# A change to a kernel

A Trainium2 kernel in raw Bass. Each change is traced through the code before it is run; then its result is given, and at the end why.

## The reference

~~~python
import numpy as np
import jax
import jax.numpy as jnp
def _softmax(x, axis=-1):
    return jax.nn.softmax(x, axis=axis)
def _gelu(x):
    return jax.nn.gelu(x, approximate=True)
def _silu(x):
    return jax.nn.silu(x)
def _sigmoid(x):
    return jax.nn.sigmoid(x)
def _layernorm(x, axis=-1, eps=1e-05):
    m = jnp.mean(x, axis=axis, keepdims=True)
    v = jnp.var(x, axis=axis, keepdims=True)
    return (x - m) / jnp.sqrt(v + eps)
def _scatter_add(tgt, idx, src, axis=0):
    return tgt.at[idx].add(src)
def _segment_sum(src, seg, n):
    return jax.ops.segment_sum(src, seg, n)
kernel_name = 'mk_gnn_ffn_d1_gnn_r8_159abd'
def setup_inputs(seed: int=0):
    np.random.seed(seed)
    _w = jnp.asarray
    def _rec_inputs():
        import jax
        import jax.numpy as jnp
        _gk = jax.random.key(seed)
        x = -0.0003713 + 1 * jax.random.normal(jax.random.fold_in(_gk, 1), (6250, 256), jnp.float32)
        src = jax.random.randint(jax.random.fold_in(_gk, 2), (200000,), 0, 6250, jnp.int32)
        dst = jax.random.randint(jax.random.fold_in(_gk, 3), (200000,), 0, 6250, jnp.int32)
        _o = jnp.argsort(dst, stable=True)
        src = src[_o]
        dst = dst[_o]
        return (x, src, dst)
    x, src, dst = _rec_inputs()
    def _L0_gnn_setup():
        import jax, jax.numpy as jnp
        import numpy as np
        N_NODES = 6250
        N_EDGES = 100000
        DIM = 256
        N_LAYERS = 3
        LN_EPS = 1e-05
        def _gcn_norm(edge_index, n_nodes, dtype):
            row, col = (edge_index[0], edge_index[1])
            loop = jnp.arange(n_nodes, dtype=edge_index.dtype)
            row = jnp.concatenate([row, loop])
            col = jnp.concatenate([col, loop])
            deg = jax.ops.segment_sum(jnp.ones(row.shape[0], dtype=dtype), col, num_segments=n_nodes)
            dinv = jnp.where(deg > 0, jax.lax.rsqrt(deg), 0.0)
            norm = dinv[row] * dinv[col]
            return (row, col, norm)
        key = jax.random.key(seed)
        ks = jax.random.split(key, 6)
        x = jax.random.normal(ks[0], (N_NODES, DIM), dtype=jnp.float32)
        edge_index = jax.random.randint(ks[1], (2, N_EDGES), 0, N_NODES, dtype=jnp.int64)
        W = jax.random.normal(ks[2], (N_LAYERS, DIM, DIM), dtype=jnp.float32) * (1.0 / np.sqrt(DIM))
        b = jax.random.normal(ks[3], (N_LAYERS, DIM), dtype=jnp.float32) * 0.02
        gamma = jnp.ones((N_LAYERS, DIM), dtype=jnp.float32)
        beta = jnp.zeros((N_LAYERS, DIM), dtype=jnp.float32)
        return {'x': x, 'W': W, 'b': b, 'gamma': gamma, 'beta': beta, 'edge_index': edge_index}
    _L0_gnn_all = _L0_gnn_setup()
    _L0_gnn_in = {k: v for k, v in _L0_gnn_all.items() if k in ('W', 'b', 'gamma', 'beta')}
    del _L0_gnn_all
    def _L0_ffn_setup():
        import jax, jax.numpy as jnp
        import numpy as np
        C = 256
        EPS = 1e-05
        N_ITERS = 30
        def _layernorm(x, w, bias):
            mu = jnp.mean(x, axis=-1, keepdims=True)
            var = jnp.mean(jnp.square(x - mu), axis=-1, keepdims=True)
            return (x - mu) * jax.lax.rsqrt(var + EPS) * w + bias
        key = jax.random.key(seed)
        kx, kw, kb, klw, klb = jax.random.split(key, 5)
        x = jax.random.normal(kx, (8, 256, C), dtype=jnp.float32)
        bound = 1.0 / np.sqrt(C)
        W = jax.random.uniform(kw, (C, C), minval=-bound, maxval=bound, dtype=jnp.float32)
        b = jax.random.uniform(kb, (C,), minval=-bound, maxval=bound, dtype=jnp.float32)
        ln_w = jnp.ones((C,), dtype=jnp.float32)
        ln_b = jnp.zeros((C,), dtype=jnp.float32)
        return {'x': x, 'ln_w': ln_w, 'ln_b': ln_b, 'W': W, 'b': b}
    _L0_ffn_all = _L0_ffn_setup()
    _L0_ffn_in = {k: v for k, v in _L0_ffn_all.items() if k in ('ln_w', 'ln_b', 'W', 'b')}
    del _L0_ffn_all
    return {'x': x, 'src': src, 'dst': dst, 'L0_gnn_W': _L0_gnn_in['W'], 'L0_gnn_b': _L0_gnn_in['b'], 'L0_gnn_gamma': _L0_gnn_in['gamma'], 'L0_gnn_beta': _L0_gnn_in['beta'], 'L0_ffn_ln_w': _L0_ffn_in['ln_w'], 'L0_ffn_ln_b': _L0_ffn_in['ln_b'], 'L0_ffn_W': _L0_ffn_in['W'], 'L0_ffn_b': _L0_ffn_in['b']}
def reference(x, src, dst, L0_gnn_W, L0_gnn_b, L0_gnn_gamma, L0_gnn_beta, L0_ffn_ln_w, L0_ffn_ln_b, L0_ffn_W, L0_ffn_b):
    import jax
    import jax.numpy as jnp
    def _L0_gnn_ref(x, W, b, gamma, beta, edge_index):
        import jax, jax.numpy as jnp
        import numpy as np
        N_NODES = 6250
        N_EDGES = 100000
        DIM = 256
        N_LAYERS = 3
        LN_EPS = 1e-05
        def _gcn_norm(edge_index, n_nodes, dtype):
            row, col = (edge_index[0], edge_index[1])
            loop = jnp.arange(n_nodes, dtype=edge_index.dtype)
            row = jnp.concatenate([row, loop])
            col = jnp.concatenate([col, loop])
            deg = jax.ops.segment_sum(jnp.ones(row.shape[0], dtype=dtype), col, num_segments=n_nodes)
            dinv = jnp.where(deg > 0, jax.lax.rsqrt(deg), 0.0)
            norm = dinv[row] * dinv[col]
            return (row, col, norm)
        n = x.shape[0]
        row, col, norm = _gcn_norm(edge_index, n, x.dtype)
        for i in range(N_LAYERS):
            h = x @ W[i]
            msg = h[row] * norm[:, None]
            h = jax.ops.segment_sum(msg, col, num_segments=n) + b[i]
            mu = jnp.mean(h, axis=-1, keepdims=True)
            var = jnp.mean((h - mu) ** 2, axis=-1, keepdims=True)
            h = (h - mu) * jax.lax.rsqrt(var + LN_EPS) * gamma[i] + beta[i]
            x = jax.nn.relu(h)
        return x
    def _L0_ffn_ref(x, ln_w, ln_b, W, b):
        import jax, jax.numpy as jnp
        import numpy as np
        C = 256
        EPS = 1e-05
        N_ITERS = 30
        def _layernorm(x, w, bias):
            mu = jnp.mean(x, axis=-1, keepdims=True)
            var = jnp.mean(jnp.square(x - mu), axis=-1, keepdims=True)
            return (x - mu) * jax.lax.rsqrt(var + EPS) * w + bias
        def step(h, _):
            h = h + 0.01 * jnp.tanh(h)
            h = h * jax.nn.sigmoid(h)
            h = _layernorm(h, ln_w, ln_b)
            h = jnp.einsum('bsc,dc->bsd', h, W) + b
            return (h, None)
        x, _ = jax.lax.scan(step, x, None, length=N_ITERS)
        return x
    edge_index = jnp.stack([src, dst])
    x = x + _L0_gnn_ref(_layernorm(x, axis=-1), L0_gnn_W, L0_gnn_b, L0_gnn_gamma, L0_gnn_beta, edge_index)
    x = x + _L0_ffn_ref(_layernorm(x, axis=-1)[None], L0_ffn_ln_w, L0_ffn_ln_b, L0_ffn_W, L0_ffn_b)[0]
    return x
_drawn_inputs = setup_inputs
def setup_inputs(seed=0):
    import zlib
    import numpy as np
    out = dict(_drawn_inputs(seed))
    spreads = {'L0_gnn_gamma': (1.0, 0.2),
     'L0_gnn_beta': (0.0, 0.1),
     'L0_ffn_ln_w': (1.0, 0.2),
     'L0_ffn_ln_b': (0.0, 0.1)}
    factors = {}
    for name, (base, spread) in spreads.items():
        noise = np.random.default_rng([zlib.crc32(name.encode()), seed]).standard_normal(out[name].shape)
        drawn = base * np.exp(spread * noise) if base else spread * noise
        out[name] = jnp.asarray(drawn.astype(out[name].dtype))
    for name, factor in factors.items():
        out[name] = (out[name] * factor).astype(out[name].dtype)
    return out
~~~

## The kernel

This version passes the check below. Parts that the changes do not touch are left out, as marked.

~~~python
import concourse.bass as bass
from concourse import mybir
from contextlib import ExitStack, nullcontext
P = 128
F32 = mybir.dt.float32
BF16 = mybir.dt.bfloat16
F16 = mybir.dt.float16
I32 = mybir.dt.int32
ALU = mybir.AluOpType
ACT = mybir.ActivationFunctionType
AX = mybir.AxisListType
EPS = 1e-5
RES_SCALE = 0.01
# ... lines 14 to 21 stand in the diff
    assert depth % unroll == 0
    body = (slots - depth) // unroll
    for k in range(depth):
        stage(k, k % unroll)
    with eng.Fori(0, body) as m:
        for u in range(unroll):
            stage(m * unroll + (depth + u), u)
    for k in range(depth + body * unroll, slots + depth):
        stage(k, k % unroll)
def build_gnn_ffn(nc, x, src, dst, gnn_w, gnn_b, gnn_gamma, gnn_beta, ffn_ln_w, ffn_ln_b, ffn_w, ffn_b, out):
    N, D = x.shape
    E = src.shape[0]
    L = gnn_w.shape[0]
    KC = D // P
    T = -(-N // P)
    LAST = N - (T - 1) * P
    CB = -(-E // (P * P))
    CH = CB * P
    FULL_CB = E // (P * P)
    FULL_ROWS = (E - FULL_CB * P * P) // P
    REST = E % P
    G = T // TS
# ... lines 44 to 52 stand in the diff
        def sem(name):
            return root.enter_context(nc.semaphore(name))
        def sb(stack, name, shape, dt=F32):
            return stack.enter_context(nc.sbuf_tensor(name, shape, dt))
        def ps(stack, name, shape, dt=F32):
            return stack.enter_context(nc.psum_tensor(name, shape, dt))
        def dram(name, shape, dt):
            return nc.dram_tensor(name, shape, dt, kind="Internal").ap()
        def row(buf, t):
            return buf[:, bass.ds(t, 1), :].rearrange("p a d -> p (a d)")
# ... lines 63 to 76 left out
        count_tab = dram("count_tab", [T, P, T * P], F16)
        range_tab = dram("range_tab", [T, 2], F32)
        h_tab = dram("h_tab", [T * P, D], F32)
        gnn = root.enter_context(ExitStack())
        dinv = sb(gnn, "dinv", [P, T])
        degs = sb(gnn, "degs", [P, T])
        scale_up = sb(gnn, "scale_up", [P, L, T])
        scale_down = sb(gnn, "scale_down", [P, L, T])
# ... lines 85 to 90 stand in the diff
        half_tile = sb(gnn, "half_tile", [P, 2, L])
        ones_f = sb(gnn, "ones_f", [P, P])
        stats6 = sb(gnn, "stats6", [P, T, 6])
        w_gnn = sb(gnn, "w_gnn", [P, L, KC, D])
        cols2 = sb(gnn, "cols2", [P, L, 2, KC])
        rows3 = sb(gnn, "rows3", [P, L, 3, D])
        x_loaded, edges_loaded, params_loaded = sem("x_loaded"), sem("edges_loaded"), sem("params_loaded")
        pad_set, const_set = sem("pad_set"), sem("const_set")
        part_done, key_done, minmax_done, tabs_stored = sem("part_done"), sem("key_done"), sem("minmax_done"), sem("tabs_stored")
        stat_done, base_made = sem("stat_done"), sem("base_made")
        thr_loaded, most_loaded, find, idx_made, rows_got, start_stored, start_loaded = (
            sem(s) for s in ("thr_loaded", "most_loaded", "find", "idx_made", "rows_got", "start_stored", "start_loaded"))
        bound, bound_pe, bound_pool = sem("bound"), sem("bound_pe"), sem("bound_pool")
        starts = sb(gnn, "starts", [1, W_ALL], I32)
        with ExitStack() as ph:
# ... lines 106 to 114 left out
            w_base = sb(ph, "w_base", [T, WPT])
            with nc.Block() as block:
# ... lines 117 to 156 left out
                                act.dma_start(cols2[:, i, j, :],
                                              v[i, :].rearrange("(k p) -> p k", p=P)).then_inc(params_loaded, 16)
                    act.wait_ge(params_loaded, 16 * 6 * L)
                @block.gpsimd
                def _(pool):
                    g = nc.gpsimd
                    g.iota(w_base[:, :], [[WIN, WPT]], base=0, channel_multiplier=P,
# ... lines 164 to 169 stand in the diff
                    g.memset(half_tile[:, :, :], 0.5)
                    g.memset(ones_h[:, :], 1.0)
                    g.memset(ones_f[:, :], 1.0)
                    g.memset(ident[:, :], 0.0).then_inc(const_set, 1)
                    pool.wait_ge(const_set, 1)
                    g.affine_select(out=ident[:, :], in_=ident[:, :], compare_op=ALU.not_equal, fill=1.0,
                                    base=0, pattern=[[-1, P]], channel_multiplier=1).then_inc(const_set, 1)
# ... lines 177 to 179 left out
                def _(dve):
# ... lines 181 to 196 left out
                    v.scalar_tensor_tensor(keys[:, :, :, 0], dst_f[:, :, :], float(T), tile_f[:, :, :],
# ... lines 198 to 201 left out
        with ExitStack() as ph:
            most = sb(ph, "most", [P, CH])
            junk = sb(ph, "junk", [P, CH])
            thr = sb(ph, "thr", [WP, WG])
            whole = sb(ph, "whole", [WP, WG])
            rest = sb(ph, "rest", [WP, WG])
            start_f = sb(ph, "start_f", [WP, WG])
            idx = sb(ph, "idx", [WP, WG], I32)
            start_i = sb(ph, "start_i", [WP, WG], I32)
            got = sb(ph, "got", [WP, WG, P])
# ... lines 212 to 217 left out
            wsum_ps = ps(ph, "wsum_ps", [P, L])
            with nc.Block() as block:
                @block.sync
                def _(sp):
                    sp.dma_start(most[0:WP, :], most_tab.rearrange("b p -> (b p)").partition_broadcast(WP)).then_inc(most_loaded, 16)
# ... lines 223 to 241 left out
                def _(dve):
# ... lines 243 to 245 left out
                    for g in range(WG):
                        if g >= 1:
                            dve.wait_ge(find, g)
                        v.tensor_scalar(junk[0:WP, :], most[0:WP, :], thr[:, g:g + 1], None, ALU.is_lt, ALU.add,
# ... lines 250 to 275 left out
                    link(v.memset(xnorm[:, 0:1], float(D) ** 0.5))
                    link(v.scalar_tensor_tensor(xnorm[:, 1:L], gmax[:, 0:L - 1], float(D) ** 0.5, norm[:, 1, 0:L - 1],
# ... lines 278 to 282 left out
                    for g in range(WG):
                        dve.wait_ge(rows_got, 16 * WG)
                        dve.wait_ge(find, WG + g)
                        v.tensor_scalar(junk[0:WP, 0:P], got[:, g, :], thr[:, g:g + 1], None, ALU.is_lt, ALU.add,
                                        accum_out=rest[:, g:g + 1]).then_inc(find, 1)
                    dve.wait_ge(find, 2 * WG)
                    v.scalar_tensor_tensor(start_f[:, :], whole[:, :], float(P), rest[:, :], ALU.mult, ALU.add).then_inc(find, 1)
                    dve.wait_ge(find, 2 * WG + 1)
                    v.tensor_copy(start_i[:, :], start_f[:, :]).then_inc(find, 1)
                    dve.wait_ge(find, 2 * WG + 2)
# ... lines 293 to 311 stand in the diff
                def late(t, n):
                    return not isinstance(t, int) or t >= n
                @block.sync
                def _(sp):
# ... lines 316 to 322 stand in the diff
                                             key_tab[bass.ds(e0, WC * P), :].rearrange("(p c) k -> p (c k)", c=WC))\
                                  .then_inc(ev_loaded[u], 16)
                    pipeline(sp, T, 2, 2, stage)
                    sp.wait_ge(strip_stored[0], 16 * ((T + 1) // 2))
                    sp.wait_ge(strip_stored[1], 16 * (T // 2))
                @block.vector
                def _(dve):
                    v = nc.vector
                    v.tensor_scalar(first_key[:, :], iota_row[:, 0:WPT], float(WIN * T), None, ALU.mult).then_inc(base_ch, 1)
                    def stage(k, u):
# ... lines 333 to 356 stand in the diff
                            last = nc.tensor.matmul(deg_ps[u][:, 0:1], strip[:, u, s, :], ones_h[:, :], start=s == 0, stop=s == T - 1)
# ... lines 358 to 373 stand in the diff
                    pipeline(pe, T, 4, 2, stage)
                @block.scalar
                def _(act):
                    def deg_copy(t, u):
                        act.wait_ge(deg_made, t + 1)
# ... lines 379 to 397 stand in the diff
                            deg_copy(k - 1, 1 - u)
                    pipeline(act, T, 2, 2, stage)
        total_made, total_done, flag_made, flag_checked = (sem(s) for s in ("total_made", "total_done", "flag_made", "flag_checked"))
        with ExitStack() as ph:
            part_sum = sb(ph, "part_sum", [P, 1])
            total_ps = ps(ph, "total_ps", [P, 1])
            with nc.Block() as block:
                @block.vector
                def _(dve):
                    nc.vector.tensor_reduce(part_sum[:, :], degs[:, :], AX.X, ALU.add).then_inc(total_made, 1)
                    dve.wait_ge(total_done, 1)
                    nc.vector.tensor_scalar(flag[:, :], total_ps[0:1, :], float(E), None, ALU.is_equal).then_inc(flag_made, 1)
# ... lines 410 to 415 left out
        h_stack = gnn.enter_context(ExitStack())
        h_split = sb(h_stack, "h_split", [P, T, 2 * D], F16)
        strips = sb(h_stack, "strips", [P, RING, T * P], F16)
        half_strip = T * P // 2
        assert CH <= half_strip
# ... lines 421 to 424 left out
        g_loaded, g_turned, g_out, split_done, onehots_ready, onehots_used, deg_done = (
            sem(s) for s in ("g_loaded", "g_turned", "g_out", "split_done", "onehots_ready", "onehots_used", "deg_done"))
        rows_loaded, rng, tab_stored, tab_loaded, cnt_ready, kdown_set = (
            sem(s) for s in ("rows_loaded", "rng", "tab_stored", "tab_loaded", "cnt_ready", "kdown_set"))
        with ExitStack() as ph:
# ... lines 430 to 434 left out
            zero_h = sb(ph, "zero_h", [P, P], F16)
            hot_row = sb(ph, "hot_row", [P, U, P], F16)
            hot_tile = sb(ph, "hot_tile", [P, U, T], F16)
            tr = [ps(ph, f"tr{i}", [P, 512]) for i in range(2)]
            deg_ps = ps(ph, "gdeg_ps", [P, T])
            with nc.Block() as block:
# ... lines 441 to 466 left out
                def _(dve):
                    v = nc.vector
                    with dve.If(counted(dve) == 0):
# ... lines 470 to 485 left out
                        def chunks(it, first):
                            for u in range(U):
                                k = it * U + u
                                if not first:
                                    dve.wait_ge(onehots_used, (it - 1) * U + u + 1)
                                v.tensor_scalar(hot_row[:, u, :], iota_h[:, 0:P], row_f[:, bass.ds(k, 1)], None, ALU.is_equal)
                                v.tensor_scalar(hot_tile[:, u, :], iota_h[:, 0:T], tile_f[:, bass.ds(k, 1)], None,
                                                ALU.is_equal).then_inc(onehots_ready, 1)
                        chunks(0, True)
                        with dve.Fori(1, CH // U) as it:
                            chunks(it, False)
                        dve.wait_ge(deg_done, 1)
                        v.tensor_copy(degs[:, :], deg_ps[:, :]).then_inc(split_done, 1)
        with ExitStack() as ph:
# ... lines 500 to 510 left out
            with nc.Block() as block:
# ... lines 512 to 522 left out
                def _(pool):
                    with pool.If(counted(pool) == 0):
                        nc.gpsimd.iota(kup, [[1, CH]], base=1, channel_multiplier=0,
                                       allow_small_or_imprecise_dtypes=True)
                        nc.gpsimd.iota(kdown, [[-1, CH]], base=CH, channel_multiplier=0,
                                       allow_small_or_imprecise_dtypes=True).then_inc(kdown_set, 1)
                @block.vector
                def _(dve):
# ... lines 531 to 536 left out
                    with dve.If(counted(dve) == 0):
                        v.tensor_scalar(thr[:, 0:1], iota_part[:, :], float(P), None, ALU.mult)
                        link(v.tensor_scalar(thr[:, 1:2], iota_part[:, :], float(P), float(P - 1), ALU.mult, ALU.add))
# ... lines 540 to 545 left out
                        link(v.tensor_scalar(pair[:, 0:1], ends[:, 0:1], -1.0, float(CH), ALU.mult, ALU.add))
                        link(v.tensor_tensor(ends[:, 2:3], ends[:, 1:2], pair[:, 0:1], ALU.subtract))
# ... lines 548 to 551 left out
                        link(v.tensor_tensor(tab_f[:, :, 0], cum[:, :], line[:, :, 1], ALU.subtract))
# ... lines 553 to 556 left out
        deg1_made, dinv_made = sem("deg1_made"), sem("dinv_made")
# ... lines 558 to 569 left out
        stat_steps, stat_steps_only, rstd_ready = sem("stat_steps"), sem("stat_steps_only"), sem("rstd_ready")
        def only(eng, always):
            return nullcontext() if always else eng.If(counted(eng) == 0)
        def rstd_of_rows(name, turn, always=True):
            small, base = stat_steps if always else stat_steps_only, 7 * turn
            with ExitStack() as ph:
                half = sb(ph, f"{name}_half", [P, T])
                with nc.Block() as block:
                    @block.vector
                    def _(dve):
                        with only(dve, always):
                            v = nc.vector
                            v.tensor_tensor(mv[:, :, 0], stats6[:, :, 1], stats6[:, :, 4], ALU.add).then_inc(small, 1)
                            v.tensor_tensor(half[:, :], stats6[:, :, 1], stats6[:, :, 4], ALU.subtract).then_inc(small, 1)
                            v.tensor_tensor(mv[:, :, 1], stats6[:, :, 2], stats6[:, :, 5], ALU.add).then_inc(small, 1)
                            dve.wait_ge(small, base + 3)
# ... lines 586 to 588 left out
                            dve.wait_ge(small, base + 6)
                            v.tensor_tensor(mv[:, :, 1], mv[:, :, 1], half[:, :], ALU.add).then_inc(small, 1)
                    @block.gpsimd
                    def _(pool):
                        with only(pool, always):
                            pool.wait_ge(small, base + 7)
                            nc.gpsimd.tensor_tensor(rstd[:, :], mv[:, :, 1], neg_half[:, :], ALU.pow).then_inc(rstd_ready, 1)
        def layer_input(dve, i, t, xr, dch, base):
            v = nc.vector
            tt = bass.ds(t, 1)
            v.tensor_scalar(xr, row(state, t), mv[:, tt, 0:1].rearrange("p a c -> p (a c)"), rstd[:, tt],
                            ALU.subtract, ALU.mult).then_inc(dch, 1)
            if i > 0:
                dve.wait_ge(dch, base + 1)
                v.tensor_tensor(xr, xr, rows3[:, i - 1, 1, :], ALU.mult).then_inc(dch, 1)
                dve.wait_ge(dch, base + 2)
                v.tensor_tensor(xr, xr, rows3[:, i - 1, 2, :], ALU.add).then_inc(dch, 1)
                dve.wait_ge(dch, base + 3)
                v.tensor_scalar(xr, xr, 0.0, None, ALU.max).then_inc(dch, 1)
        xr_made, y_made = sem("xr_made"), sem("y_made")
        x_made, x_turned, xt_copied, prod, hi_made, lo_made, dch = (
            sem(s) for s in ("x_made", "x_turned", "xt_copied", "prod", "hi_made", "lo_made", "input_steps"))
        def layer_product(i, always=True):
# ... lines 612 to 615 left out
            with ExitStack() as ph:
                xr = sb(ph, f"{nm}_xr", [P, 2, D])
                xt = sb(ph, f"{nm}_xt", [P, 2, KC, P])
                xt_ps = ps(ph, f"{nm}_xt_ps", [P, 2, 512])
                h_ps = ps(ph, f"{nm}_h_ps", [P, 2, 512])
                with nc.Block() as block:
                    def is_tile(t):
                        return not isinstance(t, int) or 0 <= t < T
                    def late(t, n):
                        return not isinstance(t, int) or t >= n
                    @block.vector
                    def _(dve):
                        with only(dve, always):
                            def stage(k, u):
                                if is_tile(k):
# ... lines 631 to 636 left out
                                if is_tile(t) and late(k, 2):
                                    dve.wait_ge(hi_made, b + t + 1)
                                    nc.vector.scalar_tensor_tensor(row(h_split, t)[:, D:2 * D], h_ps[:, u, 0:D],
                                                                   scale_up[:, i, bass.ds(t, 1)], row(h_split, t)[:, 0:D],
                                                                   ALU.mult, ALU.subtract).then_inc(lo_made, 1)
                            pipeline(dve, T, 2, 2, stage)
                    @block.tensor
                    def _(pe):
                        with only(pe, always):
                            def stage(k, u):
                                if is_tile(k):
# ... lines 648 to 650 left out
                                    for c in range(KC):
                                        last = nc.tensor.transpose(xt_ps[:, u, c * P:(c + 1) * P],
                                                                   xr[:, u, c * P:(c + 1) * P], ident[:, :])
                                    last.then_inc(x_turned, 1)
                                t = k - 1
                                if is_tile(t):
# ... lines 657 to 659 left out
                                    for c in range(KC):
                                        last = nc.tensor.matmul(h_ps[:, 1 - u, 0:D], xt[:, 1 - u, c, :], w_gnn[:, i, c, :],
                                                                start=c == 0, stop=c == KC - 1)
                                    last.then_inc(prod, 1)
                            pipeline(pe, T, 4, 2, stage)
                    @block.scalar
                    def _(act):
                        with only(act, always):
                            def stage(k, u):
                                if is_tile(k):
# ... lines 670 to 672 left out
                                    nc.scalar.activation(xt[:, u, :, :].rearrange("p c n -> p (c n)"), xt_ps[:, u, 0:D],
                                                         ACT.Copy).then_inc(xt_copied, 1)
# ... lines 675 to 685 left out
        def counted_layers():
            h_ab = (h_split[:, :, :], state[:, :, :].bitcast(F16))
            c_loaded = [sem(f"c_loaded{r}") for r in range(RING)]
            strip_done, low_out, both, biased, seen, stat_ch, tile_rstd = (
                sem(s) for s in ("strip_done", "low_out", "both", "biased", "seen", "stat_ch", "tile_rstd"))
            x_in_loaded = [sem(f"x_in_loaded{u}") for u in range(2)]
            y_ch = sem("y_ch")
            loads = [len(range(r, T, RING)) for r in range(RING)]
            DEPTH = 4
            with ExitStack() as ph:
# ... lines 696 to 704 left out
                def is_tile(t):
                    return not isinstance(t, int) or 0 <= t < T
# ... lines 707 to 712 left out
                with nc.Block() as block:
# ... lines 714 to 725 left out
                    def _(pe):
                        with pe.If(counted(pe) == 1):
                            for i in range(L):
                                h_in = h_ab[i % 2]
                                def stage(k, r):
                                    if is_tile(k):
# ... lines 732 to 734 left out
                                        for s in range(T):
                                            last = nc.tensor.matmul(acc[r][:, :], strips[:, r, s * P:(s + 1) * P],
                                                                    h_in[:, s, :], start=False, stop=s == T - 1)
                                        last.then_inc(strip_done, 1)
# ... lines 739 to 741 left out
                                    if is_tile(t):
                                        pe.wait_ge(xr_made, i * T + t + 1)
                                        await_slot(pe, xt_copied, n, t, 2)
                                        for c in range(KC):
                                            last = nc.tensor.transpose(xt_ps[:, u, c * P:(c + 1) * P],
                                                                       xr[:, u, c * P:(c + 1) * P], ident[:, :])
                                        last.then_inc(x_turned, 1)
                                    t, u = k - 2, r % 2
                                    if is_tile(t):
                                        pe.wait_ge(xt_copied, n * T + t + 1)
                                        await_slot(pe, lo_made, n, t, 2)
                                        for c in range(KC):
                                            last = nc.tensor.matmul(h_ps[:, u, 0:D], xt[:, u, c, :], w_gnn[:, n, c, :],
                                                                    start=c == 0, stop=c == KC - 1)
                                        last.then_inc(prod, 1)
# ... lines 757 to 761 left out
                    def _(act):
                        with act.If(counted(act) == 1):
                            for i in range(L):
                                h_out = h_ab[(i + 1) % 2]
                                def stage(k, r):
# ... lines 767 to 775 left out
                                    if is_tile(k):
                                        act.wait_ge(strip_done, i * T + k + 1)
                                        await_slot(act, both, i, k, 2)
                                        nc.scalar.activation(low[:, r % 2, :], acc[r][:, D:2 * D], ACT.Copy).then_inc(low_out, 1)
# ... lines 780 to 782 left out
                                    if is_tile(t):
                                        act.wait_ge(x_turned, n * T + t + 1)
                                        await_slot(act, prod, n, t, 2)
                                        for c in range(KC):
                                            last = nc.scalar.activation(xt[:, u, c, :], xt_ps[:, u, c * P:(c + 1) * P],
                                                                        ACT.Relu, scale=cols2[:, i, 0, c:c + 1],
                                                                        bias=cols2[:, i, 1, c:c + 1])
                                        last.then_inc(xt_copied, 1)
# ... lines 791 to 797 left out
                    def _(dve):
                        v = nc.vector
                        def statistics(base, t):
                            dve.wait_ge(stat_ch, base + 1)
                            v.tensor_tensor(tiny[:, 0:1], stat(t, 1), stat(t, 4), ALU.subtract).then_inc(stat_ch, 1)
                            v.scalar_tensor_tensor(tiny[:, 1:2], stat(t, 2), D * EPS, stat(t, 5), ALU.add, ALU.add)\
                             .then_inc(stat_ch, 1)
                            dve.wait_ge(stat_ch, base + 3)
# ... lines 806 to 809 left out
                            dve.wait_ge(stat_ch, base + 5)
                            v.scalar_tensor_tensor(variance(t), tiny[:, 1:2], 1.0 / D, tiny[:, 2:3], ALU.mult, ALU.add)\
                             .then_inc(stat_ch, 1)
                        with dve.If(counted(dve) == 1):
                            for i in range(L):
                                h_out = h_ab[(i + 1) % 2]
                                def stage(k, r):
                                    u = r % 2
                                    if is_tile(k):
# ... lines 819 to 831 left out
                                        v.tensor_scalar(xr[:, u, :], total[:, u, :], mean(k), rstd[:, bass.ds(k, 1)],
                                                        ALU.subtract, ALU.mult).then_inc(xr_made, 1)
# ... lines 834 to 846 left out
                                    if i < L - 1 and is_tile(t):
                                        dve.wait_ge(hi_made, n * T + t + 1)
                                        v.scalar_tensor_tensor(row(h_out, t)[:, D:2 * D], h_ps[:, u, 0:D],
                                                               scale_up[:, n, bass.ds(t, 1)], row(h_out, t)[:, 0:D],
                                                               ALU.mult, ALU.subtract).then_inc(lo_made, 1)
# ... lines 852 to 862 left out
        def layer_sum(i):
            nm = f"l{i}s"
            whole_made, h_stored, idx_ready, idx_seen, rows_ready, hot_ready, summed, free, iota_set, g_biased = (
                sem(f"{nm}_{s}") for s in ("whole", "h_stored", "idx", "idx_seen", "rows", "hot", "summed", "free", "iota", "g_biased"))
            with ExitStack() as ph:
# ... lines 868 to 884 left out
                with nc.Block() as block:
# ... lines 886 to 901 left out
                    def _(dve):
                        v = nc.vector
                        with dve.If(counted(dve) == 0):
# ... lines 905 to 912 left out
                            def body(t, s, k):
                                kk = nc.s_assert_within(k, 0, CH - 1)
                                v.tensor_scalar(hot[:, :], tile_iota[:, :], dst_col[:, bass.ds(kk, 1)], None,
                                                ALU.is_equal).then_inc(hot_ready, 1)
# ... lines 917 to 919 left out
                            def tail(t):
                                v.tensor_scalar(tile_iota[:, :], tile_iota[:, :], float(P), None, ALU.add).then_inc(iota_set, 1)
# ... lines 922 to 950 left out
        fin, x_again, x_zero = sem("fin"), sem("x_again"), sem("x_zero")
# ... lines 952 to 987 left out
        fw_loaded = sem("fw_loaded")
        fw_turned = sem("fw_turned")
        fw_dve = sem("fw_dve")
        fw_sum = sem("fw_sum")
        with ExitStack() as ph:
# ... lines 993 to 1003 left out
            with nc.Block() as block:
# ... lines 1005 to 1012 left out
                def _(pe):
                    pe.wait_ge(fw_loaded, 64)
                    for c in range(KC):
                        for d in range(KC):
                            last = nc.tensor.transpose(wt_ps[:, c, d * P:(d + 1) * P], w_nat[:, d, c * P:(c + 1) * P], ident[:, :])
                    last.then_inc(fw_turned, 1)
# ... lines 1019 to 1021 left out
                    for c in range(KC):
                        last = nc.tensor.matmul(mean_ps[:, :], mean_mat[:, :], w_scaled[:, c, :], start=c == 0, stop=c == KC - 1)
# ... lines 1024 to 1042 left out
        SLOTS = 4
        BANKS = -(-TS // 2)
        Z_LAG, TURN_LAG, VAR_LAG, PE_LAG, H_LAG = 0, 4, 3, 1, 5
# ... lines 1046 to 1049 left out
        with ExitStack() as ph:
# ... lines 1051 to 1064 left out
            def late(s, n):
                return not isinstance(s, int) or s >= n
            with nc.Block() as block:
# ... lines 1068 to 1102 left out
                def _(dve):
                    v = nc.vector
                    def stage(k, u):
# ... lines 1106 to 1112 left out
                        if on(s):
                            dve.wait_ge(rstd_done, s + 1)
                            for j in range(BANKS):
                                dve.wait_ge(prod_done, s * BANKS + j + 1)
                                for a in range(tiles(j)):
                                    i = 2 * j + a
                                    last = v.scalar_tensor_tensor(
# ... lines 1120 to 1124 left out
                        if on(s):
                            dve.wait_ge(z_done, s + 1)
                            for i in range(TS):
                                last = v.bn_stats(zst[:, i, :], z[:, (u - VAR_LAG) % SLOTS, i, :])
# ... lines 1129 to 1155 left out
                def _(pe):
                    def turn(s, u, j):
                        if late(s, 1):
                            pe.wait_ge(zt_copied, (s - 1) * BANKS + j + 1)
                        for a in range(tiles(j)):
                            for c in range(KC):
                                last = nc.tensor.transpose(zt_ps[j][:, (2 * a + c) * P:(2 * a + c + 1) * P],
                                                           z[:, u, 2 * j + a, c * P:(c + 1) * P], ident[:, :])
                        last.then_inc(z_turned, 1)
                    def multiply(s, u, j):
# ... lines 1166 to 1168 left out
                        for a in range(tiles(j)):
                            for c in range(KC):
                                last = nc.tensor.matmul(h_ps[j][:, a * D:(a + 1) * D], zt[:, u, 4 * j + 2 * a + c, :],
# ... lines 1172 to 1184 left out
        with nc.Block() as block:
# ... lines 1186 to 1191 left out
            def _(sp):
                for g in range(G):
                    sp.wait_ge(out_made, g + 1)
                    full = min((g + 1) * TS, T - 1)
# ... lines 1196 to 1217 left out
~~~

## The check

Each version is built for the chip and then run in the instruction-level simulator with its race detector on. The run must end, and the outputs must be finite and agree with the reference within bounds. A version can fail by a data race, a semaphore race, a deadlock, NaN or inf, wrong values, a read of memory that it has not written, or a refusal by the build. The simulator fills memory that was never written with NaN and refuses most reads of bytes that still belong to an earlier tile.

## Change 1, to the kernel above

~~~diff
--- before.py
+++ after.py
@@ -14,8 +14,9 @@
 N_ITERS = 30
 NO_NODE = 1 << 20
 TS = 7
-WIN = 10
-WC = 3
+WIN = 6
+WC = 2
+GW = 2
 RING = 4
 F16_TOP = 2.0 ** 14
 def pipeline(eng, slots, depth, unroll, stage):
@@ -44,9 +45,12 @@
     assert G * TS == T
     WPT = -(-P // WIN)
     W_ALL = T * WPT
-    WP = 91
+    WP = 98
     WG = W_ALL // WP
     assert WP * WG == W_ALL
+    NG = WPT // GW
+    GC = GW * WC
+    assert NG * GW == WPT and NG % 2 == 1
     KEYS = WIN * T
     root = ExitStack()
     with root:
@@ -85,6 +89,7 @@
         sigma = sb(gnn, "sigma", [P, L, 2])
         iota_row = sb(gnn, "iota_row", [P, P])
         iota_h = sb(gnn, "iota_h", [P, KEYS], F16)
+        iota_g = sb(gnn, "iota_g", [P, KEYS, GC], F16)
         iota_part = sb(gnn, "iota_part", [P, 1])
         ident_h = sb(gnn, "ident_h", [P, P], F16)
         ones_h = sb(gnn, "ones_h", [P, 1], F16)
@@ -164,6 +169,7 @@
                            allow_small_or_imprecise_dtypes=True).then_inc(base_made, 1)
                     g.iota(iota_row[:, :], [[1, P]], base=0, channel_multiplier=0, allow_small_or_imprecise_dtypes=True)
                     g.iota(iota_h[:, :], [[1, KEYS]], base=0, channel_multiplier=0, allow_small_or_imprecise_dtypes=True)
+                    g.iota(iota_g[:, :, :], [[1, KEYS], [0, GC]], base=0, channel_multiplier=0, allow_small_or_imprecise_dtypes=True)
                     g.iota(iota_part[:, :], [[0, 1]], base=0, channel_multiplier=1, allow_small_or_imprecise_dtypes=True)
                     g.memset(neg_half[:, :], -0.5)
                     g.memset(eps_tile[:, :], EPS)
@@ -293,19 +299,19 @@
                     dve.sem_inc(find, 1)
         ev_loaded = [sem(f"ev_loaded{u}") for u in range(2)]
         strip_stored = [sem(f"strip_stored{u}") for u in range(2)]
+        keys_made = sem("keys_made")
         hots_made, win_done, win_out, deg_made, deg_out, base_ch = (
             sem(s) for s in ("hots_made", "win_done", "win_out", "deg_made", "deg_out", "base_ch"))
         with ExitStack() as ph:
             ev = sb(ph, "ev", [P, 2, WPT, WC, 2])
-            key_rel = sb(ph, "key_rel", [P, 2, WPT, WC])
+            key_rel = sb(ph, "key_rel", [P, 2, WPT, WC], F16)
+            src_row = sb(ph, "src_row", [P, 2, WPT, WC], F16)
             first_key = sb(ph, "first_key", [P, WPT])
-            hot_key = sb(ph, "hot_key", [P, WPT, WC, KEYS], F16)
-            hot_src = sb(ph, "hot_src", [P, WPT, WC, P], F16)
+            hot_key = sb(ph, "hot_key", [P, NG, KEYS, GC], F16)
+            hot_src = sb(ph, "hot_src", [P, NG, P, GC], F16)
             strip = sb(ph, "strip", [P, 2, T, P], F16)
-            win_ps = [ps(ph, f"win_ps{i}", [P, 512]) for i in range(2)]
+            win_ps = [ps(ph, f"win_ps{i}", [P, GW, 512]) for i in range(2)]
             deg_ps = [ps(ph, f"deg_ps{i}", [P, 512]) for i in range(2)]
-            def width(j):
-                return min(WIN, P - WIN * j)
             with nc.Block() as block:
                 def is_tile(t):
                     return not isinstance(t, int) or 0 <= t < T
@@ -316,7 +322,7 @@
                     def stage(k, u):
                         if is_tile(k):
                             if late(k, 2):
-                                sp.wait_ge(hots_made, (k - 1) * WPT)
+                                sp.wait_ge(keys_made, (k - 1) * 2)
                             for j in range(WPT):
                                 e0 = sp.value_load(starts[0:1, bass.ds(k * WPT + j, 1)], min_val=0, max_val=E)
                                 sp.dma_start(ev[:, u, j, :, :].rearrange("p c k -> p (c k)"),
@@ -333,24 +339,26 @@
                         if not is_tile(k):
                             return
                         dve.wait_ge(ev_loaded[u], (k - u) * (8 * WPT) + 16 * WPT)
-                        dve.wait_ge(base_ch, 2 * k + 1)
+                        dve.wait_ge(base_ch, k + 1)
                         v.tensor_tensor(key_rel[:, u, :, :], ev[:, u, :, :, 0],
-                                        first_key[:, :].unsqueeze(2).to_broadcast([P, WPT, WC]), ALU.subtract).then_inc(base_ch, 1)
-                        dve.wait_ge(base_ch, 2 * k + 2)
+                                        first_key[:, :].unsqueeze(2).to_broadcast([P, WPT, WC]), ALU.subtract).then_inc(keys_made, 1)
+                        v.tensor_copy(src_row[:, u, :, :], ev[:, u, :, :, 1]).then_inc(keys_made, 1)
+                        dve.wait_ge(keys_made, 2 * k + 2)
                         v.tensor_scalar(first_key[:, :], first_key[:, :], float(P * T), None, ALU.add).then_inc(base_ch, 1)
-                        for j in range(WPT):
+                        for g in range(NG):
                             if late(k, 1):
-                                dve.wait_ge(win_done, (k - 1) * WPT + j + 1)
-                            for c in range(WC):
-                                v.tensor_scalar(hot_src[:, j, c, :], iota_h[:, 0:P], ev[:, u, j, c, 1:2], None, ALU.is_equal)
-                                last = v.tensor_scalar(hot_key[:, j, c, :], iota_h[:, :], key_rel[:, u, j, c:c + 1], None,
-                                                       ALU.is_equal)
-                            last.then_inc(hots_made, 1)
+                                dve.wait_ge(win_done, (k - 1) * NG + g + 1)
+                            def chunks(buf, n):
+                                return buf[:, u, g * GW:(g + 1) * GW, :].rearrange("p j c -> p (j c)")\
+                                    .unsqueeze(1).to_broadcast([P, n, GC])
+                            v.tensor_tensor(hot_src[:, g, :, :], iota_g[:, 0:P, :], chunks(src_row, P), ALU.is_equal)
+                            v.tensor_tensor(hot_key[:, g, :, :], iota_g[:, :, :], chunks(key_rel, KEYS),
+                                            ALU.is_equal).then_inc(hots_made, 1)
                     pipeline(dve, T, 2, 2, stage)
                 @block.tensor
                 def _(pe):
                     def degrees(t, u):
-                        pe.wait_ge(win_out, (t + 1) * WPT)
+                        pe.wait_ge(win_out, (t + 1) * NG)
                         if late(t, 2):
                             pe.wait_ge(deg_out, t - 1)
                         for s in range(T):
@@ -358,16 +366,17 @@
                         last.then_inc(deg_made, 1)
                     def stage(k, u):
                         if is_tile(k):
-                            for j in range(WPT):
-                                pe.wait_ge(hots_made, k * WPT + j + 1)
-                                b = (u * WPT + j) % 2
-                                if j >= 2 or late(k, 1):
-                                    pe.wait_ge(win_out, k * WPT + j - 1)
-                                for c in range(WC):
-                                    last = nc.tensor.matmul(win_ps[b][:, 0:KEYS], hot_src[:, j, c, :], hot_key[:, j, c, :],
-                                                            start=c == 0, stop=c == WC - 1)
+                            for g in range(NG):
+                                pe.wait_ge(hots_made, k * NG + g + 1)
+                                b = (u * NG + g) % 2
+                                if g >= 2 or late(k, 1):
+                                    pe.wait_ge(win_out, k * NG + g - 1)
+                                for j in range(GW):
+                                    for c in range(WC):
+                                        last = nc.tensor.matmul(win_ps[b][:, j, 0:KEYS], hot_src[:, g, :, j * WC + c],
+                                                                hot_key[:, g, :, j * WC + c], start=c == 0, stop=c == WC - 1)
                                 last.then_inc(win_done, 1)
-                                if j == 4 and is_tile(k - 1) and late(k, 1):
+                                if g == 2 and is_tile(k - 1) and late(k, 1):
                                     degrees(k - 1, 1 - u)
                         elif k == T:
                             degrees(k - 1, 1 - u)
@@ -379,19 +388,26 @@
                         nc.scalar.activation(degs[:, bass.ds(t, 1)], deg_ps[u][:, 0:1], ACT.Copy).then_inc(deg_out, 1)
                     def stage(k, u):
                         if is_tile(k):
-                            for j in range(WPT):
-                                if j == 0 and late(k, 2):
+                            for g in range(NG):
+                                if g == 0 and late(k, 2):
                                     act.wait_ge(deg_made, k - 1)
                                     act.wait_ge(strip_stored[u], (k - u) * 8)
-                                act.wait_ge(win_done, k * WPT + j + 1)
-                                b = (u * WPT + j) % 2
-                                w = width(j)
-                                nc.scalar.activation(
-                                    strip[:, u, :, WIN * j:WIN * j + w].rearrange("p s d -> p d s"),
-                                    win_ps[b][:, 0:w * T].rearrange("p (d s) -> p d s", d=w), ACT.Copy).then_inc(win_out, 1)
-                                if j == 8 and is_tile(k - 1) and late(k, 1):
+                                act.wait_ge(win_done, k * NG + g + 1)
+                                b = (u * NG + g) % 2
+                                first, full, part = g * GW * WIN, GW, 0
+                                if first + GW * WIN > P:
+                                    full, part = divmod(P - first, WIN)
+                                last = nc.scalar.activation(
+                                    strip[:, u, :, first:first + full * WIN].rearrange("p s (j d) -> p j d s", d=WIN),
+                                    win_ps[b][:, 0:full, 0:KEYS].rearrange("p j (d s) -> p j d s", d=WIN), ACT.Copy)
+                                if part:
+                                    last = nc.scalar.activation(
+                                        strip[:, u, :, P - part:P].rearrange("p s d -> p d s"),
+                                        win_ps[b][:, full, 0:part * T].rearrange("p (d s) -> p d s", d=part), ACT.Copy)
+                                last.then_inc(win_out, 1)
+                                if g == 6 and is_tile(k - 1) and late(k, 1):
                                     deg_copy(k - 1, 1 - u)
-                            act.wait_ge(win_out, (k + 1) * WPT)
+                            act.wait_ge(win_out, (k + 1) * NG)
                             act.dma_start(count_tab[bass.ds(k, 1), :, :].rearrange("a p m -> p (a m)"),
                                           strip[:, u, :, :].rearrange("p s d -> p (s d)")).then_inc(strip_stored[u], 16)
                         elif k == T:
~~~

### Trace

1. Hunks in order.
 - Constants: `WIN` 10→6, `WC` 3→2, new `GW = 2`.
 - Shapes: `WP` 91→98, new `NG`, `GC` and an assert.
 - New `iota_g` [P, KEYS, GC] F16 and its iota on gpsimd.
 - New semaphore `keys_made`. `key_rel` becomes F16, `src_row` F16 is new, `hot_key`/`hot_src` are regrouped, `win_ps` becomes two tiles of two banks, and `width` is removed.
 - sync: the slot wait moves from `hots_made` to `keys_made`.
 - DVE: `base_ch` and `keys_made` are renumbered, and one-hots are made by `tensor_tensor`, two per group.
 - PE: four matmuls per group into two banks; `degrees` moves to g == 2.
 - ACT: one or two copies per group; `deg_copy` moves to g == 6.

2. Sizes. N = 6250 gives T = 49 and LAST = 106. `WPT` = ceil(128/6) = 22. `W_ALL` = 1078 = 98·11, so `WG` = 11 and the assert holds. `NG` = 11 is odd, 11·2 = 22, `GC` = 4, `KEYS` = 294. The later uses `iota_h[:, 0:P]` and `iota_h[:, 0:T]` still fit in 294.

3. Space. `hot_key` takes 11·294·4·2 = 25872 B against 38220 before. `hot_src` takes 11264 against 9984. `iota_g` adds 2352 B, `iota_h` loses 392, and `starts` grows by 1764 B for the later phases. The growth is small and the full total cannot be formed. PSUM in this phase: 2·2 banks for `win_ps` plus 2 for `deg_ps` makes 6 of 8.

4. Can sync overwrite `ev` early? At k = 2 it waits `keys_made` ≥ 2, the two increments of stage 0; at k = 48 it waits 94, which is stages 0 to 46. The only readers of `ev` are now the subtraction and the `tensor_copy`, both of which increment `keys_made`. Slot u was last read in stage k-2, so the count is exact. `ev_loaded[u]`: 22 loads of 16 give 352 per visit; at k = 2 the wait is 2·176 + 352 = 704, two visits. It matches.

5. DVE chain. `base_ch` is 1 after the prologue and gains one per stage, so `wait_ge(base_ch, k + 1)` sees the latest `first_key`. `wait_ge(keys_made, 2 * k + 2)` precedes both the `first_key` update and the one-hots, covering the write-after-read and both F16 reads. Rewriting `key_rel[:, u]` at k+2 follows the waits of stage k+1 on `win_done` up to (k+1)·11, which PE reached only after `hots_made` of stage k. Ordered.

6. One-hot reuse. Stage k, group g waits `win_done` ≥ (k-1)·11 + g + 1. For k = 1, g = 0 that is 1, the first group's last matmul. PE waits `hots_made` ≥ k·11 + g + 1. The increment sits on `hot_key`, issued after `hot_src` in the strict FIFO of VectorE. Both count series fit.

7. b = (u·11 + g) % 2 has the parity of 11k + g, since u has the parity of k. Group n = 11k + g reuses the tile of n-2 and needs `win_out` ≥ n-1; the code waits `k * NG + g - 1`. Each `[:, j, 0:KEYS]` is 1176 B inside its own 2 KiB bank, and `start` comes once per bank, so neither group clears the other's bits.

8. ACT views. For g = 0 the output is strip columns 0:12 as (j 2, d 6, s 49) and the input is [2, 294] as (2, 6, 49); three free dims each. For g = 10, `first` = 120 and 132 > 128, so `divmod(8, 6)` = (1, 2): columns 120:126 from bank 0, then 126:128 from `[:, 1, 0:98]`. Coverage is complete. The increment on the second copy follows the first in ACT's FIFO. Reading several PSUM banks with one instruction is allowed on trn2.

9. Deadlock? PE at g == 2 of stage k calls `degrees(k-1)`, waiting `win_out` ≥ 11k, all from ACT stage k-1. ACT needs `deg_made` ≥ k at g == 6, which PE gives before group 3. ACT at g == 0 waits `deg_made` ≥ k-1, given during PE stage k-1. k == T drains the last tile. No cycle.

10. Is a capacity of 256 enough? Six nodes average 192 edges with a deviation near 14, so 256 is about 4.6 deviations away. A miss would make the degree total differ from E, so `flag` would be 0 and select the other path.

11. Which values enter F16? `src_row` holds rows up to 127, exact. Real edges give `key_rel` from 0 to several hundred, exact below 2048, and rounding above cannot fall under 294. But what of the padding? E = 200000 while CH·P = 212992, so 12992 entries are pads. In tile 48 the real nodes end at offset 105; windows 18 to 21 start at offset 108 or more, so their start is the number of smaller keys, 200000, and all 256 loaded entries are pads. Window 17 also runs into them.

12. Value of a pad key. The fill is in lines left out; the only printed constant for it is `NO_NODE = 1 << 20`, and keys are dst·49 + tile, so about 51.4 million. Even 1048576 unscaled, less `first_key` near 306000, leaves about 742000. The old `key_rel` was fp32 and held this. The new one is F16, whose largest finite value is 65504, so the subtraction would store inf. The comparison with `iota_g` would still give 0, so counts stay right. The Trainium skill does not say how VectorE converts an overflow, nor is there a clamp in the printed lines.

13. Weighing. Slots, counts, shapes and views close. What remains is inf in `key_rel` at stage 48, met on every schedule if pads carry `NO_NODE` and the conversion does not saturate. It would not reach the output, so the failure depends on non-finite intermediates being refused. The forecast is an inf on the way, with a pass close behind because the comparison would absorb it.

Verdict before the run: it produces NaN or inf (chance of passing: 50 in 100).

### Result

The version produced NaN or inf.

~~~text
NonfiniteError: key_rel has 34986 nonfinite elements, 23.2421875%
~~~

## Trying a fix

Step 12 found it. 34986 is 294·119 and 23.2421875% is 119/512: `chunks(key_rel, KEYS)` repeats one group's 512 entries 294 times, and 119 are nonfinite, likely the pads of window 17. The subtraction must bound its fp32 key before the F16 store; `src_row`, read first, raised nothing.

~~~diff
--- before.py
+++ after.py
@@ -341,6 +341,7 @@
                         dve.wait_ge(ev_loaded[u], (k - u) * (8 * WPT) + 16 * WPT)
                         dve.wait_ge(base_ch, k + 1)
-                        v.tensor_tensor(key_rel[:, u, :, :], ev[:, u, :, :, 0],
-                                        first_key[:, :].unsqueeze(2).to_broadcast([P, WPT, WC]), ALU.subtract).then_inc(keys_made, 1)
+                        v.scalar_tensor_tensor(key_rel[:, u, :, :], ev[:, u, :, :, 0], float(P * T * T + KEYS),
+                                               first_key[:, :].unsqueeze(2).to_broadcast([P, WPT, WC]),
+                                               ALU.min, ALU.subtract).then_inc(keys_made, 1)
                         v.tensor_copy(src_row[:, u, :, :], ev[:, u, :, :, 1]).then_inc(keys_made, 1)
                         dve.wait_ge(keys_made, 2 * k + 2)
~~~

The cap is 307622, above every real key (at most 306249). Less the last window's `first_key`, 307230, it leaves 392, which matches none of 0 to 293. Pads reach only windows near the last nodes, so differences stay far below 65504. Semaphores and space are unchanged. The risks are the broadcast operand in `scalar_tensor_tensor` and a fault hidden after stage 48, such as a window above 256 edges; neither looks likely. Chance of passing: 85 in 100.

The patched version passed the check.

The run confirms that the cap is enough and that `scalar_tensor_tensor` accepts the broadcast operand; the patched version was not run on a chip. The patch cures the overflow at its source, adds no wait and no buffer, and keeps `key_rel` in F16, so nothing of the change is given up. That the 119 entries are pads of window 17 stays a guess, since the fill lies in left-out lines. No other printed place needs the cap.

## Why change 1 failed

A value must fit the type of the buffer that it is stored in, even where the comparison that follows would ignore it. The rule comes from the F16 range and from the check's demand for finite data. The fp32 `key_rel` protected these lines before. On a chip inf, or 65504 if the conversion saturates, equals no entry of `iota_g`, so the counts would stay right even without the cap, which there serves only to keep the buffer finite; that is not run.

The trace in hindsight. The forecast was right. Steps 11 and 12 decided it, and they hold. Step 12 rested on a left-out fill line and on an open question about the conversion. The message settles that `key_rel` did become non-finite in the simulator, and it settles step 13's doubt whether the check refuses a non-finite intermediate that never reaches the output. The pass of the patched version, which bounds only this difference, bears the cause out.

To carry over. When a buffer is narrowed from fp32 to F16, follow the sentinel or pad values through the arithmetic as well as the real data, and look for a clamp before the narrowing store.
